# A change to a kernel

A Trainium2 kernel in raw Bass. Each change is traced through the code before it is run; then its result is given, and at the end why.

## The inputs

The reference program's inputs, by name, type and shape:

~~~text
x: float32 [8, 128, 512]
itok_B_9_3973: int32 [8]
condB_codebook: float32 [8]
L0_cond_conv_w: float32 [1, 1, 5]
L0_ffn_w_gate: float32 [1376, 512]
L0_ffn_w_up: float32 [1376, 512]
L0_ffn_w_down: float32 [512, 1376]
L1_cond_weight: float32 [512, 512]
L1_cond_scale_log: float32 [512, 4, 1]
L1_cond_lora_A: float32 [64, 512]
L1_cond_lora_B: float32 [512, 64]
L1_ffn_W_base: float32 [512, 512]
L1_ffn_b_base: float32 [512]
L1_ffn_lora_A: float32 [16, 8, 512]
L1_ffn_lora_B: float32 [16, 512, 8]
L1_ffn_router_W: float32 [16, 512]
L1_ffn_router_b: float32 [16]
L1_ffn_domain_prior: float32 [16]
L1_ffn_active: int32 [4]
~~~

## The kernel

This version passes the check below. Parts that the changes do not touch are left out, as marked.

~~~python
from contextlib import ExitStack
import concourse.bass as bass
from concourse import mybir
F32 = mybir.dt.float32
F32R = mybir.dt.float32r
BF16 = mybir.dt.bfloat16
I16 = mybir.dt.int16
I32 = mybir.dt.int32
ALU = mybir.AluOpType
ACT = mybir.ActivationFunctionType
AX = mybir.AxisListType
P = 128
NB, E, H = 8, 128, 512
F = 1376
KH = H // P
KF = -(-F // P)
FL = F - (KF - 1) * P
CHUNKS = [(0, 464), (464, 464), (928, 448)]
NC = len(CHUNKS)
NCB = 8
NT = NCB - 1
GROUP = 128
RANK0 = 64
LORA0_FACTOR = 32.0 / RANK0
NE, NACT, RK = 16, 4, 8
ZC = NACT * RK
ZL = ZC + NACT
MC = H + ZL
ZS = 3 * ZC + 2
TAPS = 5
SMALL = NCB + TAPS + NB + NACT
NW = float(F * H)
QMAX = 127.0
EPS = 1e-5
WARM_UP = 4
FOLDS_BEFORE_UP = 2
UP_ROUNDED_BY_ACT = 1
DOWN_PARTS = [(0, 3, P), (3, 3, P), (6, 2, P), (8, 2, P), (KF - 1, 1, FL)]
def build(nc, x, small, w_gate_t, w_up_t, w_down_t, cond_w, scale_log, lora0, w_base_t, b_base,
          lora1, router, out):
    with ExitStack() as ctx:
        def sb(name, shape, dt=F32):
            return ctx.enter_context(nc.sbuf_tensor(name, shape, dt))
        def sem(name):
            return ctx.enter_context(nc.semaphore(name))
        bank = [ctx.enter_context(nc.psum_tensor(f"bank{i}", [P, 512], F32)) for i in range(8)]
        bank_hT = [bank[0][:].bitcast(BF16), bank[1][:].bitcast(BF16)]
        bank_down = bank[2]
        bank_xT = bank[3][:].bitcast(BF16)
        bank_zl = bank[3]
        bank_zt = [bank[3], bank[1]]
        bank_zr = bank[0]
        bank_zs = [bank[3], bank[1]]
        bank_m = [bank[7], bank[6], bank[0], bank[1]]
# ... lines 55 to 57 left out
        bank_sel = bank[0]
        bank_b = bank[1]
        bank_conv = bank[3][:, 0:NB]
        bank_total = [bank[3][:, NB:NB + KH], bank[5][:, 0:KH]]
        bank_warm = bank[7]
        bank_g = [bank[4], bank[6]]
        bank_u = [bank[5], bank[7]]
        xs = sb("xs", [P, NB, H])
        raw = [sb("raw_gate_down", [P, KF * H]), sb("raw_up", [P, KH * F])]
        raw_gate = raw[0][:, 0:KH * F].rearrange("p (k f) -> p k f", k=KH)
        raw_up = raw[1][:, :].rearrange("p (k f) -> p k f", k=KH)
        raw_down = raw[0][:, :].rearrange("p (j h) -> p j h", j=KF)
# ... lines 70 to 89 left out
        ident_b = sb("ident_b", [P, P], BF16)
        ones = sb("ones", [P, P])
# ... lines 92 to 123 left out
        b_stack = sb("b_stack", [ZS, H], F32R)
# ... lines 125 to 137 left out
        wsum = sb("wsum", [P, 3, len(DOWN_PARTS)])
        wtot = sb("wtot", [P, 3])
        wscale = sb("wscale", [P, 3])
        winv = sb("winv", [P, 3])
        w127 = sb("w127", [P, 3])
        tern_g = sb("tern_g", [P, KH, F], BF16)
        tern_u = sb("tern_u", [P, KH, F], BF16)
        tern_d = sb("tern_d", [P, KF, H], BF16)
        junk_a = tern_d[:].rearrange("p j h -> p (j h)")[:, 0:4 * H]
        tern_i = sb("tern_i", [P, 2, KH * CHUNKS[0][1]], I16)
        xq_i = lora_sb[:, 0, :].bitcast(I16).rearrange("p (i h) -> p i h", i=2)
        xq_b = lora_sb[:, 1, :].bitcast(BF16).rearrange("p (i h) -> p i h", i=2)
        xq_t = l1a.bitcast(BF16).rearrange("p (i k e) -> p i k e", i=2, k=KH)
        cond_flat = cond[:].rearrange("p k h -> p (k h)")
        silu = cond_flat[:, 0:2 * CHUNKS[0][1]].rearrange("p (i f) -> p i f", i=2)
        res = cond_flat[:, 2 * H:4 * H].rearrange("p (i h) -> p i h", i=2)
        hbuf = [raw[1][:, i * F:(i + 1) * F] for i in range(2)]
        h_i = raw[1][:, 2 * F:3 * F].bitcast(I16).rearrange("p (i f) -> p i f", i=2)
        h_b = raw[1][:, 3 * F:4 * F].bitcast(BF16).rearrange("p (i f) -> p i f", i=2)
# ... lines 157 to 164 left out
        m_h = sb("m_h", [P, KH, MC], F32R)
# ... lines 166 to 177 left out
        zt = diag_h[0:ZS, :, :]
# ... lines 179 to 182 left out
        ld_gate = [sem(f"ld_gate{k}") for k in range(KH)]
        ld_up = [sem(f"ld_up{k}") for k in range(KH)]
        ld_down = [sem(f"ld_down{i}") for i in range(len(DOWN_PARTS))]
        stored = [sem("stored_even"), sem("stored_odd")]
        iota_done = sem("iota_done")
        ident_done = sem("ident_done")
        eps_done = sem("eps_done")
# ... lines 190 to 196 left out
        delta_done = sem("delta_done")
# ... lines 198 to 214 left out
        yexp_done = sem("yexp_done")
        wsum_done = [sem("gsum_done"), sem("usum_done"), sem("dsum_done")]
        wtot_ps = sem("wtot_ps")
        wtot_read = sem("wtot_read")
        winv_done = sem("winv_done")
        tern_int = sem("tern_int")
        tern_out = sem("tern_out")
        fold_ps = sem("fold_ps")
        folds_ps = sem("folds_ps")
        mh_done = sem("mh_done")
        ml_done = sem("ml_done")
        xq_done = sem("xq_done")
        xt_ps = sem("xt_ps")
        xt_done = sem("xt_done")
        gu_ps = sem("gu_ps")
# ... lines 230 to 240 left out
        x1l_done = sem("x1l_done")
# ... lines 242 to 246 left out
        zs_done = sem("zs_done")
        zt_ps = sem("zt_ps")
        zt_done = sem("zt_done")
        y_ps = sem("y_ps")
        res_done = sem("res_done")
        dve_chain = sem("dve_chain")
        def chunk_no(b, c):
            return NC * b + c
        block = ctx.enter_context(nc.Block())
        @block.sync
        def _(sp):
            cond_v = cond_w.rearrange("(k p) h -> p k h", p=P)
            for k in range(KH):
                sp.dma_start(cond[:, k, :], cond_v[:, k, :]).then_inc(ld_cond[k], 16)
            for b in range(NB):
                sp.dma_start(xs[:, b, :], x[b]).then_inc(ld_x[b], 16)
            gate_v = w_gate_t.rearrange("(k p) f -> p k f", p=P)
            up_v = w_up_t.rearrange("(k p) f -> p k f", p=P)
            for k in range(KH):
                sp.dma_start(raw_gate[:, k, :], gate_v[:, k, :]).then_inc(ld_gate[k], 16)
            sp.dma_start(wcat[:, :, 0:H], w_base_t.rearrange("(k p) c -> p k c", p=P)).then_inc(ld_wbase, 16)
            for k in range(KH):
                sp.dma_start(raw_up[:, k, :], up_v[:, k, :]).then_inc(ld_up[k], 16)
            sp.wait_ge(tern_out, NC)
            for i, (j0, n, rows) in enumerate(DOWN_PARTS):
                src = w_down_t[j0 * P:j0 * P + (n - 1) * P + rows, :].rearrange("(j p) h -> p j h", p=rows)
                sp.dma_start(raw_down[0:rows, j0:j0 + n, :], src).then_inc(ld_down[i], 16)
            for b in range(NB):
                sp.wait_ge(res_done, b + 1)
                sp.dma_start(out[b], res[:, b % 2, :]).then_inc(stored[b % 2], 16)
            for i in range(2):
                sp.wait_ge(stored[i], 16 * (NB // 2))
        @block.gpsimd
        def _(pool):
            pool.iota(diff[:], [[-1, P]], 0, 1, allow_small_or_imprecise_dtypes=True).then_inc(iota_done, 1)
            pool.iota(pick[:], [[0, NACT], [-1, RK]], 0, 1, allow_small_or_imprecise_dtypes=True).then_inc(iota_done, 1)
            pool.iota(part[:], [[0, 1]], 0, 1, allow_small_or_imprecise_dtypes=True).then_inc(iota_done, 1)
            pool.memset(sel_er[:], 0.0).then_inc(iota_done, 1)
            pool.iota(t_iota[:], [[1, H]], 0, 0, allow_small_or_imprecise_dtypes=True).then_inc(iota_done, 1)
            pool.memset(ones[:], 1.0).then_inc(iota_done, 1)
            pool.memset(bias_rows[:], 1.0).then_inc(iota_done, 1)
            pool.wait_ge(iota_done, 7)
            pool.memset(bias_rows[:, 0:3 * ZC], 0.0).then_inc(iota_done, 2)
            pool.tensor_scalar(low_row[:], part[:], float(2 * ZC), None, ALU.is_ge).then_inc(rows_done, 1)
            pool.tensor_scalar(tmp_row[:], part[:], float(3 * ZC), None, ALU.is_equal).then_inc(rows_done, 1)
            pool.wait_ge(rows_done, 2)
            pool.tensor_tensor(low_row[:], low_row[:], tmp_row[:], ALU.subtract).then_inc(rows_done, 1)
            pool.wait_ge(rows_done, 3)
            pool.tensor_scalar(sign_row[:], low_row[:], -2.0, 1.0, ALU.mult, ALU.add).then_inc(rows_done, 1)
            pool.tensor_scalar(two_row[:], part[:], float(3 * ZC), 1.0, ALU.is_lt, ALU.add).then_inc(rows_done, 1)
            pool.wait_ge(ld_small, 16)
            pool.tensor_scalar(band[:], diff[:], -2.0, cw[:, 0:1], ALU.is_equal, ALU.mult).then_inc(band_step, 1)
            for i in range(1, TAPS):
                pool.tensor_scalar(band_t[:], diff[:], float(i - 2), cw[:, i:i + 1], ALU.is_equal,
                                   ALU.mult).then_inc(band_step, 1)
                pool.wait_ge(band_step, 2 * i)
                pool.tensor_tensor(band[:], band[:], band_t[:], ALU.add)\
                    .then_inc(band_step if i < TAPS - 1 else band_done, 1)
                if i < TAPS - 1:
                    pool.wait_ge(band_step, 2 * i + 1)
            pool.wait_ge(delta_done, KH)
            for k in range(0, KH, 2):
                pool.wait_ge(value_done, k + 1)
                pool.tensor_tensor(cond[:, k, :], cond[:, k, :], delta[:, k, :], ALU.add).then_inc(weff_done, 1)
        @block.scalar
        def _(act):
# ... lines 313 to 337 left out
            def weight_sum(i, k, src, rows=P):
                n = src.shape[1] * (src.shape[2] if len(src.shape) > 2 else 1)
                dst = junk_a[0:rows, 0:n]
                if k > 0:
                    act.wait_ge(wsum_done[i], k)
                elif i > 0:
                    act.wait_ge(wsum_done[i - 1], KH)
                if len(src.shape) > 2:
                    dst = dst.rearrange("p (j h) -> p j h", j=src.shape[1])
                act.activation(dst, src, ACT.Abs, accum_out=wsum[0:rows, i, k:k + 1]).then_inc(wsum_done[i], 1)
            act.wait_ge(eps_done, 1)
            for k in range(KH):
                act.wait_ge(ld_gate[k], 16)
                weight_sum(0, k, raw_gate[:, k, :])
            act.wait_ge(b_ps, 1)
            act.wait_ge(rows_done, 5)
            act.activation(b_full[:], bank_b[0:ZS, :], ACT.Copy, scale=two_row[0:ZS, :]).then_inc(b_full_done, 1)
            for k in range(KH):
                act.wait_ge(ld_up[k], 16)
                weight_sum(1, k, raw_up[:, k, :])
            act.wait_ge(conv_ps, 1)
            act.activation(yexp[:], bank_conv, ACT.Exp, scale=-1.0).then_inc(yexp_done, 1)
            act.wait_ge(sel_read, 2)
            act.activation(log_prior[:], lg[:, 0, :], ACT.Ln, bias=eps12[:, 0:1]).then_inc(lp_done, 1)
            def m_high(k):
                act.wait_ge(fold_ps, k + 1)
                act.activation(m_h[:, k, 0:H], bank_m[k][:], ACT.Copy).then_inc(mh_done, 1)
            m_high(0)
            m_high(1)
            act.wait_ge(winv_done, 2)
            act.wait_ge(tern_out, NC)
            c = UP_ROUNDED_BY_ACT
            f0, w = CHUNKS[c]
            act.activation(tern_i[:, c % 2, 0:KH * w].rearrange("p (k f) -> p k f", k=KH),
                           raw_up[:, :, f0:f0 + w], ACT.Copy, scale=winv[:, 1:2]).then_inc(tern_int, 1)
            def silu_chunk(b, c):
                n = chunk_no(b, c)
                w = CHUNKS[c][1]
                act.wait_ge(gu_ps, n + 1)
                if n >= 2:
                    act.wait_ge(hmul_done, n - 1)
                act.activation(silu[:, n % 2, 0:w], bank_g[n % 2][:, 0:w], ACT.Silu,
                               scale=s_g[:, b:b + 1]).then_inc(silu_done, 1)
            def hidden_round(b):
                act.wait_ge(hscale_done, b + 1)
                if b >= 2:
                    act.wait_ge(hb_done, b - 1)
                act.activation(h_i[:, b % 2, :], hbuf[b % 2], ACT.Copy,
                               scale=hq[:, b:b + 1]).then_inc(hint_done, 1)
            def hidden_evacuate(b):
                for half, (j0, j1) in enumerate(((0, 6), (6, KF - 1))):
                    act.wait_ge(ht_ps, 2 * b + half + 1)
                    if b >= 2 and half == 0:
                        act.wait_ge(down_ps, b - 1)
                    src = bank_hT[half]
                    if half == 1:
                        act.activation(h_t[0:FL, b % 2, KF - 1, :], src[0:FL, (j1 - j0) * P:(j1 - j0 + 1) * P],
                                       ACT.Copy).then_inc(ht_done, 1)
                    act.activation(h_t[:, b % 2, j0:j1, :],
                                   src[:, 0:(j1 - j0) * P].rearrange("p (j e) -> p j e", e=P),
                                   ACT.Copy).then_inc(ht_done, 1)
            def x1_high(b):
                act.wait_ge(x1t_ps, b + 1)
                act.activation(x1t_h[:, b, :, :], bank_down[:].rearrange("p (k e) -> p k e", k=KH),
                               ACT.Copy).then_inc(x1h_done, 1)
            for b in range(NB + 2):
                if b < NB:
                    silu_chunk(b, 0)
                if b >= 2:
                    x1_high(b - 2)
                if b == 0:
                    m_high(2)
                    m_high(3)
                    act.wait_ge(folds_ps, 1)
                    act.activation(m_h[:, :, H:MC], bank_ms[:, 0:KH * ZL].rearrange("p (k c) -> p k c", k=KH),
                                   ACT.Copy).then_inc(mh_done, 1)
                    for i, (j0, n, rows) in enumerate(DOWN_PARTS):
                        act.wait_ge(ld_down[i], 16)
                        weight_sum(2, i, raw_down[0:rows, j0:j0 + n, :], rows)
                if b < NB:
                    silu_chunk(b, 1)
                if 1 <= b <= NB:
                    hidden_evacuate(b - 1)
                if b < NB:
                    silu_chunk(b, 2)
                    hidden_round(b)
            for half in range(2):
                act.wait_ge(zlt_ps, half + 1)
                act.activation(zlt[:, 4 * half * P:4 * (half + 1) * P], bank_zt[half][0:ZL, :],
                               ACT.Copy).then_inc(zlt_done, 1)
            act.wait_ge(lmax_done, 1)
            act.activation(ex[:], lg[:], ACT.Exp).then_inc(ex_done, 1)
            for i in range(2):
                act.wait_ge(zt_ps, i + 1)
                act.activation(zt[:, 4 * i:4 * i + 4, :], bank_zs[i][0:ZS, :].rearrange("p (b e) -> p b e", b=4),
                               ACT.Copy).then_inc(zt_done, 1)
        @block.tensor
        def _(pe):
            pe.wait_ge(ident_done, 2)
            pe.wait_ge(iota_done, 5)
            for i in range(WARM_UP):
                pe.matmul(bank_warm[:], ident[:], t_iota[:], start=True, stop=True)
            pe.wait_ge(lora_scaled, 1)
            for k in range(KH):
                pe.matmul(bank_delta[k][:], lora_bt[:, k * P:(k + 1) * P], lora_a,
                          start=True, stop=True).then_inc(delta_ps, 1)
            pe.wait_ge(sel_done, 2)
            pe.wait_ge(ld_exp, 48)
            pe.wait_ge(delta_done, 1)
            for k in range(KH):
                pe.matmul(bank_sel[:, k * ZL:k * ZL + ZC], l1a[:, k * P:(k + 1) * P], sel_er[:, 0:ZC],
# ... lines 449 to 451 left out
            for i in range(2):
                mm = pe.matmul(bank_sel[:, KH * ZL + i * NACT:KH * ZL + (i + 1) * NACT], pr_bc[:, i, :],
                               sel_e[:], start=True, stop=True)
            mm.then_inc(sel_ps, 1)
            for t in range(NT):
                pe.wait_ge(diag_done, 2 * (t + 1))
                pe.wait_ge(mask_done, t + 1)
                for k in range(KH):
# ... lines 460 to 462 left out
                    if t == NT - 1:
                        mm.then_inc(cb_ps, 1)
                    elif k == KH - 1:
                        mm.then_inc(mask_used, 1)
            pe.wait_ge(iota_done, 9)
            pe.wait_ge(delta_done, 2)
            pe.matmul(bank_b[0:ZS, :], sel_er[:], l1b, start=True, stop=False)
            pe.matmul(bank_b[0:ZS, :], bias_rows[:], bb[:], start=False, stop=True).then_inc(b_ps, 1)
            def weight_total(i, dst, parts):
                pe.wait_ge(wsum_done[i], parts)
                pe.matmul(dst, ones[:], wsum[:, i, 0:parts], start=True, stop=True).then_inc(wtot_ps, 1)
            def conv():
                pe.wait_ge(band_done, 1)
                pe.wait_ge(ymean_done, 1)
                pe.wait_ge(wtot_read, 1)
                pe.matmul(bank_conv, band[:], ymean[:], start=True, stop=True).then_inc(conv_ps, 1)
            pe.wait_ge(delta_done, KH)
            weight_total(0, bank_total[0], KH)
            pe.wait_ge(weff_done, KH)
            pe.wait_ge(ld_wbase, 16)
            pe.wait_ge(sel_read, 3)
            pe.wait_ge(b_full_done, 1)
            for k in range(KH):
                for o in range(KH):
                    mm = pe.matmul(bank_m[k][:], cond[:, o, k * P:(k + 1) * P], wcat[:, o, 0:H],
                                   start=(o == 0), stop=(o == KH - 1))
                mm.then_inc(fold_ps, 1)
                for o in range(KH):
                    mm = pe.matmul(bank_ms[:, k * ZL:(k + 1) * ZL], cond[:, o, k * P:(k + 1) * P],
                                   wcat[:, o, H:MC], start=(o == 0), stop=(o == KH - 1))
                if k == KH - 1:
                    mm.then_inc(folds_ps, 1)
                if k == 0:
                    conv()
                if k == FOLDS_BEFORE_UP - 1:
                    weight_total(1, bank_total[1], KH)
            def x_transposes(b):
                pe.wait_ge(xq_done, b + 1)
                pe.wait_ge(ident_done, 2)
                if b == 0:
                    pe.wait_ge(yexp_done, 1)
                else:
                    pe.wait_ge(xt_done, b)
                if b == 2:
                    pe.wait_ge(wtot_read, 3)
                for k in range(KH):
                    mm = pe.transpose(bank_xT[:, k * P:(k + 1) * P], xq_b[:, b % 2, k * P:(k + 1) * P],
                                      ident_b[:])
                mm.then_inc(xt_ps, 1)
            def gate_up(b, c):
                n = chunk_no(b, c)
                f0, w = CHUNKS[c]
                if c == 0:
                    pe.wait_ge(xt_done, b + 1)
                if b == 0:
                    pe.wait_ge(tern_out, NC + c + 1)
                if n == 0:
                    pe.wait_ge(wtot_read, 2)
                if n == 1:
                    pe.wait_ge(ml_done, 2)
                if n >= 2:
                    pe.wait_ge(silu_done, n - 1)
                    pe.wait_ge(hmul_done, n - 1)
                for dst, w_t in ((bank_g[n % 2], tern_g), (bank_u[n % 2], tern_u)):
                    for k in range(KH):
                        mm = pe.matmul(dst[:, 0:w], xq_t[:, b % 2, k, :], w_t[:, k, f0:f0 + w],
                                       start=(k == 0), stop=(k == KH - 1))
                mm.then_inc(gu_ps, 1)
# ... lines 531 to 553 left out
            def x1_transposes(b):
                pe.wait_ge(x1_done, b + 1)
                for k in range(KH):
                    mm = pe.transpose(bank_down[:, k * P:(k + 1) * P], xs[:, b, k * P:(k + 1) * P], ident[:])
                mm.then_inc(x1t_ps, 1)
            def z_logits(half):
                b0 = 4 * half
                pe.wait_ge(x1l_done, b0 + 4)
                if half == 0:
                    pe.wait_ge(xt_done, NB)
                else:
                    pe.wait_ge(ht_done, 3 * NB)
                n = 0
                for k in range(KH):
                    for m, a in ((m_h, x1t_h), (m_h, x1t_l), (m_l, x1t_h)):
                        mm = pe.matmul(bank_zt[half][0:ZL, :], m[:, k, H:MC], a[:, b0:b0 + 4, k, :],
                                       start=(n == 0), stop=(n == 3 * KH - 1))
                        n += 1
                mm.then_inc(zlt_ps, 1)
            def z_rows():
                pe.wait_ge(zlt_done, 2)
                for b in range(NB):
                    mm = pe.transpose(bank_zr[:, b * ZL:(b + 1) * ZL], zlt[:, b * P:(b + 1) * P],
                                      ident[0:ZL, 0:ZL])
                mm.then_inc(zl_ps, 1)
            def layer1(b):
                dst = bank[4 + b % 4]
                if b < 4:
                    n = chunk_no(NB - 1, NC - 1) - (1 if b // 2 != (NC * NB - 1) % 2 else 0)
                    pe.wait_ge(silu_done, n + 1)
                    pe.wait_ge(hmul_done, n + 1)
                else:
                    pe.wait_ge(res_done, b - 3)
                pe.wait_ge(x1l_done, b + 1)
                n = 0
                for k in range(KH):
                    for a, m in ((x1t_h, m_h), (x1t_h, m_l), (x1t_l, m_h)):
                        pe.matmul(dst[:], a[:, b, k, :], m[:, k, 0:H], start=(n == 0), stop=False)
                        n += 1
            def experts(b):
                pe.wait_ge(zt_done, b // 4 + 1)
                pe.wait_ge(b_done, 1)
                pe.matmul(bank[4 + b % 4][:], zt[:, b, :], b_stack[:], start=False,
                          stop=True).then_inc(y_ps, 1)
            x_transposes(0)
            for b in range(NB):
                gate_up(b, 0)
                if b == 1:
                    pe.wait_ge(xt_done, 2)
                    weight_total(2, bank_zl[:, 0:len(DOWN_PARTS)], len(DOWN_PARTS))
                if b >= 2:
                    x1_transposes(b - 2)
                gate_up(b, 1)
# ... lines 607 to 619 left out
            layer1(2)
            x1_transposes(last)
            z_logits(0)
            layer1(3)
            z_logits(1)
            z_rows()
            pe.wait_ge(zs_done, 1)
            for b in range(NB):
                mm = pe.transpose(bank_zs[b // 4][0:ZS, (b % 4) * P:(b % 4 + 1) * P], zstack[:, b, :], ident[:])
                if b % 4 == 3:
                    mm.then_inc(zt_ps, 1)
            for b in range(NB):
                if b >= 1 and b + 3 < NB:
                    layer1(b + 3)
                experts(b)
        @block.vector
        def _(dve):
            links = [0]
            def link(ins):
                links[0] += 1
                ins.then_inc(dve_chain, 1)
                dve.wait_ge(dve_chain, links[0])
            dve.memset(wsum[:], 0.0).then_inc(eps_done, 1)
            link(dve.memset(eps12[:], 1e-12))
            dve.wait_ge(iota_done, 1)
# ... lines 645 to 654 left out
            def t(i):
                return th[:, i:i + 1]
# ... lines 657 to 692 left out
            def x_sum(b):
                dve.wait_ge(ld_x[b], 16)
                link(dve.scalar_tensor_tensor(junk[:], t_iota[:], len_f[:, b:b + 1], xs[:, b, :], ALU.is_lt,
                                              ALU.mult, accum_out=ysum[:, b:b + 1]))
            for i in range(NT):
                if i >= 4:
                    dve.wait_ge(mask_used, i - 3)
                dve.tensor_scalar(mask[i % 4], cond[:], t(i), None, ALU.is_gt).then_inc(mask_done, 1)
                if i == 3:
                    dve.wait_ge(sel_ps, 1)
# ... lines 703 to 705 left out
                                    .rearrange("p (i a) -> p i a", i=2)).then_inc(sel_read, 2)
                    x_sum(0)
                    x_sum(1)
            for b in range(2, NB):
                x_sum(b)
            for k in range(KH):
                dve.wait_ge(cb_ps, k + 1)
                v = cond[:, k, :].rearrange("p (g i) -> p g i", g=KH)
                dve.scalar_tensor_tensor(v, bank_cb[k][:].rearrange("p (g i) -> p g i", g=KH), cbn[:, 0:1],
                                         scl[:, k, :].unsqueeze(2).broadcast_to([P, KH, GROUP]),
                                         ALU.add, ALU.mult).then_inc(value_done, 1)
            dve.wait_ge(delta_done, KH)
            dve.wait_ge(value_done, KH)
            for k in range(1, KH, 2):
                dve.tensor_tensor(cond[:, k, :], cond[:, k, :], delta[:, k, :], ALU.add).then_inc(weff_done, 1)
            dve.tensor_tensor(ymean[:], ysum[:], len_r[:], ALU.mult).then_inc(ymean_done, 1)
            def weight_scale(i, src):
                dve.wait_ge(wtot_ps, i + 1)
                dve.tensor_reduce(wtot[:, i:i + 1], src, AX.X, ALU.add).then_inc(wtot_read, 1)
                dve.wait_ge(wtot_read, i + 1)
                link(dve.tensor_scalar(wscale[:, i:i + 1], wtot[:, i:i + 1], 1.0 / NW, EPS, ALU.mult, ALU.max))
                dve.tensor_scalar(w127[:, i:i + 1], wscale[:, i:i + 1], 1.0 / QMAX, None, ALU.mult)
                dve.reciprocal(winv[:, i:i + 1], wscale[:, i:i + 1]).then_inc(winv_done, 1)
                dve.wait_ge(winv_done, i + 1)
            def ternary(i, dst, src, n_before, buf, rows=P, by_act=False):
                n = src.shape[1] * src.shape[2]
                tmp = tern_i[0:rows, buf, 0:n].rearrange("p (k f) -> p k f", k=src.shape[1])
                if by_act:
                    dve.wait_ge(tern_int, 1)
                else:
                    if n_before >= 2:
                        dve.wait_ge(tern_out, n_before - 1)
                    link(dve.tensor_scalar(tmp, src, winv[0:rows, i:i + 1], None, ALU.mult))
                dve.tensor_scalar(dst, tmp, 1.0, -1.0, ALU.min, ALU.max).then_inc(tern_out, 1)
            weight_scale(0, bank_total[0])
            for c, (f0, w) in enumerate(CHUNKS):
                ternary(0, tern_g[:, :, f0:f0 + w], raw_gate[:, :, f0:f0 + w], c, c % 2)
            dve.wait_ge(yexp_done, 1)
            link(dve.tensor_scalar(yexp[:], yexp[:], 1.0, None, ALU.add))
            link(dve.reciprocal(gate[:], yexp[:]))
# ... lines 746 to 751 left out
            def x_dequant(b0, b1):
                dve.tensor_scalar(s_g[:, b0:b1], arow[:, b0:b1], w127[:, 0:1], None, ALU.mult)
                link(dve.tensor_scalar(s_u[:, b0:b1], arow[:, b0:b1], w127[:, 1:2], None, ALU.mult))
# ... lines 755 to 772 left out
            def m_low(k):
                dve.wait_ge(mh_done, k + 1)
                if k < KH:
                    dst, src, high = m_l[:, k, 0:H], bank_m[k][:], m_h[:, k, 0:H]
                else:
                    src = bank_ms[:, 0:KH * ZL].rearrange("p (k c) -> p k c", k=KH)
                    dst, high = m_l[:, :, H:MC], m_h[:, :, H:MC]
                dve.tensor_tensor(dst, src, high.bitcast(F32), ALU.subtract).then_inc(ml_done, 1)
            m_low(0)
            m_low(1)
            weight_scale(1, bank_total[1])
            x_dequant(0, 2)
            for c, (f0, w) in enumerate(CHUNKS):
                ternary(1, tern_u[:, :, f0:f0 + w], raw_up[:, :, f0:f0 + w], NC + c, c % 2,
                        by_act=c == UP_ROUNDED_BY_ACT)
            def x_evacuate(b):
                dve.wait_ge(xt_ps, b + 1)
                if b >= 2:
                    dve.wait_ge(gu_ps, NC * (b - 1))
                dve.tensor_copy(xq_t[:, b % 2, :, :], bank_xT[:, 0:H].rearrange("p (k e) -> p k e", k=KH))\
                    .then_inc(xt_done, 1)
            def hidden_chunk(b, c):
                n = chunk_no(b, c)
                f0, w = CHUNKS[c]
                dve.wait_ge(silu_done, n + 1)
                if c == 0 and b >= 2:
                    dve.wait_ge(hint_done, b - 1)
                if n == 0:
                    dve.wait_ge(tern_out, 2 * NC)
                hs = hbuf[b % 2][:, f0:f0 + w]
                dve.tensor_tensor(hs, bank_u[n % 2][:, 0:w], silu[:, n % 2, 0:w], ALU.mult)\
                    .then_inc(hmul_done, 1)
                dve.wait_ge(hmul_done, n + 1)
                link(dve.tensor_reduce(hmax[:, b % 2, c:c + 1], hs, AX.X, ALU.max, apply_absolute_value=True))
            def hidden_scale(b):
                o = slice(b, b + 1)
                link(dve.tensor_reduce(hred[:, o], hmax[:, b % 2, :], AX.X, ALU.max))
                link(dve.tensor_scalar(harow[:, o], hred[:, o], s_u[:, o], EPS, ALU.mult, ALU.max))
                link(dve.reciprocal(hrec[:, o], harow[:, o]))
                dve.tensor_scalar(hq[:, o], hrec[:, o], QMAX, s_u[:, o], ALU.mult, ALU.mult)\
                    .then_inc(hscale_done, 1)
            def hidden_bf16(b):
                dve.wait_ge(hint_done, b + 1)
                if b >= 2:
                    dve.wait_ge(ht_ps, 2 * (b - 1))
                dve.tensor_copy(h_b[:, b % 2, :], h_i[:, b % 2, :]).then_inc(hb_done, 1)
            def residual(b):
# ... lines 820 to 822 left out
                dve.scalar_tensor_tensor(xs[:, b, :], bank_down[:], s_d[:, o], xs[:, b, :],
                                         ALU.mult, ALU.add).then_inc(x1_done, 1)
            def x1_low(b):
                dve.wait_ge(x1h_done, b + 1)
                dve.tensor_tensor(x1t_l[:, b, :, :], bank_down[:].rearrange("p (k e) -> p k e", k=KH),
                                  x1t_h[:, b, :, :].bitcast(F32), ALU.subtract).then_inc(x1l_done, 1)
            x_evacuate(0)
            for b in range(NB + 2):
                if b < NB:
                    hidden_chunk(b, 0)
                if b == 0:
                    for k in range(2, KH + 1):
                        m_low(k)
                if b == 3:
                    stacked_b()
                if 1 <= b <= NB:
                    hidden_bf16(b - 1)
                if b == 1:
                    weight_scale(2, bank_zl[:, 0:len(DOWN_PARTS)])
                    for i, (j0, n, rows) in enumerate(DOWN_PARTS):
                        ternary(2, tern_d[0:rows, j0:j0 + n, :], raw_down[0:rows, j0:j0 + n, :], 2 * NC + i, i % 2, rows)
                if b >= 2:
                    x1_low(b - 2)
                if b < NB:
                    hidden_chunk(b, 1)
                if b + 1 < NB:
                    x_evacuate(b + 1)
                if b < NB:
                    hidden_chunk(b, 2)
                    hidden_scale(b)
                if 1 <= b <= NB:
# ... lines 854 to 878 left out
            dve.tensor_copy(zstack[:, :, 2 * ZC:3 * ZC], high)
            dve.tensor_tensor(zstack[:, :, ZC:2 * ZC], zz[:], high, ALU.subtract).then_inc(zs_done, 1)
            for b in range(NB):
                dve.wait_ge(y_ps, b + 1)
                if b >= 2:
                    dve.wait_ge(stored[b % 2], 16 * (b // 2))
                dve.tensor_tensor(res[:, b % 2, :], bank[4 + b % 4][:], xs[:, b, :], ALU.add)\
                    .then_inc(res_done, 1)
def kernel(x, itok_B_9_3973, condB_codebook, L0_cond_conv_w, L0_ffn_w_gate, L0_ffn_w_up, L0_ffn_w_down,
           L1_cond_weight, L1_cond_scale_log, L1_cond_lora_A, L1_cond_lora_B, L1_ffn_W_base, L1_ffn_b_base,
           L1_ffn_lora_A, L1_ffn_lora_B, L1_ffn_router_W, L1_ffn_router_b, L1_ffn_domain_prior, L1_ffn_active):
# ... lines 890 to 912 left out
    for name, a in layout.items():
        a = np.ascontiguousarray(a)
        arrays[f"in_{name}"] = a
        args[name] = nc.dram_tensor(f"in_{name}", a.shape, mybir.dt.from_np(a.dtype), kind="ExternalInput").ap()
    args["out"] = nc.dram_tensor("out_x", (NB, E, H), F32, kind="ExternalOutput").ap()
# ... lines 918 to 921 left out
~~~

## The check

Each version is built for the chip and then run in the instruction-level simulator with its race detector on. The run must end, and the outputs must be finite and agree with the reference within bounds. A version can fail by a data race, a semaphore race, a deadlock, NaN or inf, wrong values, a read of memory that it has not written, or a refusal by the build. The simulator fills memory that was never written with NaN and refuses most reads of bytes that still belong to an earlier tile.

## Change 1, to the kernel above

~~~diff
--- before.py
+++ after.py
@@ -33,7 +33,6 @@
 QMAX = 127.0
 EPS = 1e-5
 WARM_UP = 4
-FOLDS_BEFORE_UP = 2
 UP_ROUNDED_BY_ACT = 1
 DOWN_PARTS = [(0, 3, P), (3, 3, P), (6, 2, P), (8, 2, P), (KF - 1, 1, FL)]
 def build(nc, x, small, w_gate_t, w_up_t, w_down_t, cond_w, scale_log, lora0, w_base_t, b_base,
@@ -47,7 +46,6 @@
         bank_hT = [bank[0][:].bitcast(BF16), bank[1][:].bitcast(BF16)]
         bank_down = bank[2]
         bank_xT = bank[3][:].bitcast(BF16)
-        bank_zl = bank[3]
         bank_zt = [bank[3], bank[1]]
         bank_zr = bank[0]
         bank_zs = [bank[3], bank[1]]
@@ -58,10 +56,11 @@
         bank_sel = bank[0]
         bank_b = bank[1]
         bank_conv = bank[3][:, 0:NB]
-        bank_total = [bank[3][:, NB:NB + KH], bank[5][:, 0:KH]]
+        bank_total = [bank[3][:, NB:NB + KH], bank[5][:, 0:KH], bank[5][:, KH:KH + len(DOWN_PARTS)]]
         bank_warm = bank[7]
         bank_g = [bank[4], bank[6]]
         bank_u = [bank[5], bank[7]]
+        bank_y = [bank[i] for i in (4, 5, 6, 7, 2, 0, 4, 5)]
         xs = sb("xs", [P, NB, H])
         raw = [sb("raw_gate_down", [P, KF * H]), sb("raw_up", [P, KH * F])]
         raw_gate = raw[0][:, 0:KH * F].rearrange("p (k f) -> p k f", k=KH)
@@ -150,7 +149,6 @@
         xq_t = l1a.bitcast(BF16).rearrange("p (i k e) -> p i k e", i=2, k=KH)
         cond_flat = cond[:].rearrange("p k h -> p (k h)")
         silu = cond_flat[:, 0:2 * CHUNKS[0][1]].rearrange("p (i f) -> p i f", i=2)
-        res = cond_flat[:, 2 * H:4 * H].rearrange("p (i h) -> p i h", i=2)
         hbuf = [raw[1][:, i * F:(i + 1) * F] for i in range(2)]
         h_i = raw[1][:, 2 * F:3 * F].bitcast(I16).rearrange("p (i f) -> p i f", i=2)
         h_b = raw[1][:, 3 * F:4 * F].bitcast(BF16).rearrange("p (i f) -> p i f", i=2)
@@ -183,7 +181,7 @@
         ld_gate = [sem(f"ld_gate{k}") for k in range(KH)]
         ld_up = [sem(f"ld_up{k}") for k in range(KH)]
         ld_down = [sem(f"ld_down{i}") for i in range(len(DOWN_PARTS))]
-        stored = [sem("stored_even"), sem("stored_odd")]
+        stored = sem("stored")
         iota_done = sem("iota_done")
         ident_done = sem("ident_done")
         eps_done = sem("eps_done")
@@ -273,9 +271,8 @@
                 sp.dma_start(raw_down[0:rows, j0:j0 + n, :], src).then_inc(ld_down[i], 16)
             for b in range(NB):
                 sp.wait_ge(res_done, b + 1)
-                sp.dma_start(out[b], res[:, b % 2, :]).then_inc(stored[b % 2], 16)
-            for i in range(2):
-                sp.wait_ge(stored[i], 16 * (NB // 2))
+                sp.dma_start(out[b], xs[:, b, :]).then_inc(stored, 16)
+            sp.wait_ge(stored, 16 * NB)
         @block.gpsimd
         def _(pool):
             pool.iota(diff[:], [[-1, P]], 0, 1, allow_small_or_imprecise_dtypes=True).then_inc(iota_done, 1)
@@ -349,27 +346,44 @@
             for k in range(KH):
                 act.wait_ge(ld_gate[k], 16)
                 weight_sum(0, k, raw_gate[:, k, :])
+            for k in range(KH):
+                act.wait_ge(ld_up[k], 16)
+                weight_sum(1, k, raw_up[:, k, :])
             act.wait_ge(b_ps, 1)
             act.wait_ge(rows_done, 5)
             act.activation(b_full[:], bank_b[0:ZS, :], ACT.Copy, scale=two_row[0:ZS, :]).then_inc(b_full_done, 1)
-            for k in range(KH):
-                act.wait_ge(ld_up[k], 16)
-                weight_sum(1, k, raw_up[:, k, :])
+            def m_high(k):
+                act.wait_ge(fold_ps, k + 1)
+                act.activation(m_h[:, k, 0:H], bank_m[k][:], ACT.Copy).then_inc(mh_done, 1)
+            for i, (j0, n, rows) in enumerate(DOWN_PARTS):
+                act.wait_ge(ld_down[i], 16)
+                weight_sum(2, i, raw_down[0:rows, j0:j0 + n, :], rows)
+                if i == 1:
+                    m_high(0)
+                    act.wait_ge(winv_done, 2)
+                    act.wait_ge(tern_out, NC)
+                    f0, w = CHUNKS[UP_ROUNDED_BY_ACT]
+                    act.activation(tern_i[:, UP_ROUNDED_BY_ACT % 2, 0:KH * w].rearrange("p (k f) -> p k f", k=KH),
+                                   raw_up[:, :, f0:f0 + w], ACT.Copy, scale=winv[:, 1:2]).then_inc(tern_int, 1)
             act.wait_ge(conv_ps, 1)
             act.activation(yexp[:], bank_conv, ACT.Exp, scale=-1.0).then_inc(yexp_done, 1)
             act.wait_ge(sel_read, 2)
             act.activation(log_prior[:], lg[:, 0, :], ACT.Ln, bias=eps12[:, 0:1]).then_inc(lp_done, 1)
-            def m_high(k):
-                act.wait_ge(fold_ps, k + 1)
-                act.activation(m_h[:, k, 0:H], bank_m[k][:], ACT.Copy).then_inc(mh_done, 1)
-            m_high(0)
             m_high(1)
-            act.wait_ge(winv_done, 2)
-            act.wait_ge(tern_out, NC)
-            c = UP_ROUNDED_BY_ACT
-            f0, w = CHUNKS[c]
-            act.activation(tern_i[:, c % 2, 0:KH * w].rearrange("p (k f) -> p k f", k=KH),
-                           raw_up[:, :, f0:f0 + w], ACT.Copy, scale=winv[:, 1:2]).then_inc(tern_int, 1)
+            m_high(2)
+            act.wait_ge(winv_done, 3)
+            for i, (j0, n, rows) in enumerate(DOWN_PARTS):
+                if i % 2 == 0:
+                    act.wait_ge(tern_out, 2 * NC + max(i - 1, 0))
+                    act.activation(tern_i[0:rows, 0, 0:n * H].rearrange("p (k f) -> p k f", k=n),
+                                   raw_down[0:rows, j0:j0 + n, :], ACT.Copy,
+                                   scale=winv[0:rows, 2:3]).then_inc(tern_int, 1)
+            def x_evacuate(b):
+                act.wait_ge(xt_ps, b + 1)
+                if b >= 2:
+                    act.wait_ge(gu_ps, NC * (b - 1))
+                act.activation(xq_t[:, b % 2, :, :], bank_xT[:, 0:H].rearrange("p (k e) -> p k e", k=KH),
+                               ACT.Copy).then_inc(xt_done, 1)
             def silu_chunk(b, c):
                 n = chunk_no(b, c)
                 w = CHUNKS[c][1]
@@ -400,24 +414,23 @@
                 act.wait_ge(x1t_ps, b + 1)
                 act.activation(x1t_h[:, b, :, :], bank_down[:].rearrange("p (k e) -> p k e", k=KH),
                                ACT.Copy).then_inc(x1h_done, 1)
+            x_evacuate(0)
             for b in range(NB + 2):
                 if b < NB:
                     silu_chunk(b, 0)
                 if b >= 2:
                     x1_high(b - 2)
                 if b == 0:
-                    m_high(2)
                     m_high(3)
                     act.wait_ge(folds_ps, 1)
                     act.activation(m_h[:, :, H:MC], bank_ms[:, 0:KH * ZL].rearrange("p (k c) -> p k c", k=KH),
                                    ACT.Copy).then_inc(mh_done, 1)
-                    for i, (j0, n, rows) in enumerate(DOWN_PARTS):
-                        act.wait_ge(ld_down[i], 16)
-                        weight_sum(2, i, raw_down[0:rows, j0:j0 + n, :], rows)
                 if b < NB:
                     silu_chunk(b, 1)
                 if 1 <= b <= NB:
                     hidden_evacuate(b - 1)
+                if b + 1 < NB:
+                    x_evacuate(b + 1)
                 if b < NB:
                     silu_chunk(b, 2)
                     hidden_round(b)
@@ -434,7 +447,7 @@
         @block.tensor
         def _(pe):
             pe.wait_ge(ident_done, 2)
-            pe.wait_ge(iota_done, 5)
+            pe.wait_ge(iota_done, 6)
             for i in range(WARM_UP):
                 pe.matmul(bank_warm[:], ident[:], t_iota[:], start=True, stop=True)
             pe.wait_ge(lora_scaled, 1)
@@ -453,6 +466,9 @@
                 mm = pe.matmul(bank_sel[:, KH * ZL + i * NACT:KH * ZL + (i + 1) * NACT], pr_bc[:, i, :],
                                sel_e[:], start=True, stop=True)
             mm.then_inc(sel_ps, 1)
+            def weight_total(i, dst, parts):
+                pe.wait_ge(wsum_done[i], parts)
+                pe.matmul(dst, ones[:], wsum[:, i, 0:parts], start=True, stop=True).then_inc(wtot_ps, 1)
             for t in range(NT):
                 pe.wait_ge(diag_done, 2 * (t + 1))
                 pe.wait_ge(mask_done, t + 1)
@@ -464,20 +480,29 @@
                         mm.then_inc(cb_ps, 1)
                     elif k == KH - 1:
                         mm.then_inc(mask_used, 1)
+                if t == NT - 2:
+                    pe.wait_ge(delta_done, KH)
+                    weight_total(0, bank_total[0], KH)
             pe.wait_ge(iota_done, 9)
             pe.wait_ge(delta_done, 2)
             pe.matmul(bank_b[0:ZS, :], sel_er[:], l1b, start=True, stop=False)
             pe.matmul(bank_b[0:ZS, :], bias_rows[:], bb[:], start=False, stop=True).then_inc(b_ps, 1)
-            def weight_total(i, dst, parts):
-                pe.wait_ge(wsum_done[i], parts)
-                pe.matmul(dst, ones[:], wsum[:, i, 0:parts], start=True, stop=True).then_inc(wtot_ps, 1)
             def conv():
                 pe.wait_ge(band_done, 1)
                 pe.wait_ge(ymean_done, 1)
                 pe.wait_ge(wtot_read, 1)
                 pe.matmul(bank_conv, band[:], ymean[:], start=True, stop=True).then_inc(conv_ps, 1)
-            pe.wait_ge(delta_done, KH)
-            weight_total(0, bank_total[0], KH)
+            def x_transposes(b):
+                pe.wait_ge(xq_done, b + 1)
+                pe.wait_ge(ident_done, 2)
+                if b == 0:
+                    pe.wait_ge(yexp_done, 1)
+                else:
+                    pe.wait_ge(xt_done, b)
+                for k in range(KH):
+                    mm = pe.transpose(bank_xT[:, k * P:(k + 1) * P], xq_b[:, b % 2, k * P:(k + 1) * P],
+                                      ident_b[:])
+                mm.then_inc(xt_ps, 1)
             pe.wait_ge(weff_done, KH)
             pe.wait_ge(ld_wbase, 16)
             pe.wait_ge(sel_read, 3)
@@ -493,22 +518,13 @@
                 if k == KH - 1:
                     mm.then_inc(folds_ps, 1)
                 if k == 0:
+                    weight_total(1, bank_total[1], KH)
+                if k == 1:
                     conv()
-                if k == FOLDS_BEFORE_UP - 1:
-                    weight_total(1, bank_total[1], KH)
-            def x_transposes(b):
-                pe.wait_ge(xq_done, b + 1)
-                pe.wait_ge(ident_done, 2)
-                if b == 0:
-                    pe.wait_ge(yexp_done, 1)
-                else:
-                    pe.wait_ge(xt_done, b)
-                if b == 2:
-                    pe.wait_ge(wtot_read, 3)
-                for k in range(KH):
-                    mm = pe.transpose(bank_xT[:, k * P:(k + 1) * P], xq_b[:, b % 2, k * P:(k + 1) * P],
-                                      ident_b[:])
-                mm.then_inc(xt_ps, 1)
+                if k == 2:
+                    pe.wait_ge(wtot_read, 2)
+                    weight_total(2, bank_total[2], len(DOWN_PARTS))
+                    x_transposes(0)
             def gate_up(b, c):
                 n = chunk_no(b, c)
                 f0, w = CHUNKS[c]
@@ -517,7 +533,7 @@
                 if b == 0:
                     pe.wait_ge(tern_out, NC + c + 1)
                 if n == 0:
-                    pe.wait_ge(wtot_read, 2)
+                    pe.wait_ge(wtot_read, 3)
                 if n == 1:
                     pe.wait_ge(ml_done, 2)
                 if n >= 2:
@@ -577,30 +593,28 @@
                                       ident[0:ZL, 0:ZL])
                 mm.then_inc(zl_ps, 1)
             def layer1(b):
-                dst = bank[4 + b % 4]
                 if b < 4:
                     n = chunk_no(NB - 1, NC - 1) - (1 if b // 2 != (NC * NB - 1) % 2 else 0)
                     pe.wait_ge(silu_done, n + 1)
                     pe.wait_ge(hmul_done, n + 1)
+                elif b == 4:
+                    pe.wait_ge(x1l_done, NB)
+                elif b == 5:
+                    pe.wait_ge(zs_done, 1)
                 else:
-                    pe.wait_ge(res_done, b - 3)
+                    pe.wait_ge(res_done, b - 5)
                 pe.wait_ge(x1l_done, b + 1)
                 n = 0
                 for k in range(KH):
                     for a, m in ((x1t_h, m_h), (x1t_h, m_l), (x1t_l, m_h)):
-                        pe.matmul(dst[:], a[:, b, k, :], m[:, k, 0:H], start=(n == 0), stop=False)
+                        pe.matmul(bank_y[b][:], a[:, b, k, :], m[:, k, 0:H], start=(n == 0), stop=False)
                         n += 1
             def experts(b):
                 pe.wait_ge(zt_done, b // 4 + 1)
                 pe.wait_ge(b_done, 1)
-                pe.matmul(bank[4 + b % 4][:], zt[:, b, :], b_stack[:], start=False,
-                          stop=True).then_inc(y_ps, 1)
-            x_transposes(0)
+                pe.matmul(bank_y[b][:], zt[:, b, :], b_stack[:], start=False, stop=True).then_inc(y_ps, 1)
             for b in range(NB):
                 gate_up(b, 0)
-                if b == 1:
-                    pe.wait_ge(xt_done, 2)
-                    weight_total(2, bank_zl[:, 0:len(DOWN_PARTS)], len(DOWN_PARTS))
                 if b >= 2:
                     x1_transposes(b - 2)
                 gate_up(b, 1)
@@ -620,17 +634,18 @@
             layer1(2)
             x1_transposes(last)
             z_logits(0)
+            z_logits(1)
             layer1(3)
-            z_logits(1)
             z_rows()
+            layer1(4)
             pe.wait_ge(zs_done, 1)
             for b in range(NB):
                 mm = pe.transpose(bank_zs[b // 4][0:ZS, (b % 4) * P:(b % 4 + 1) * P], zstack[:, b, :], ident[:])
                 if b % 4 == 3:
                     mm.then_inc(zt_ps, 1)
             for b in range(NB):
-                if b >= 1 and b + 3 < NB:
-                    layer1(b + 3)
+                if b >= 5:
+                    layer1(b)
                 experts(b)
         @block.vector
         def _(dve):
@@ -706,8 +721,30 @@
                                     .rearrange("p (i a) -> p i a", i=2)).then_inc(sel_read, 2)
                     x_sum(0)
                     x_sum(1)
-            for b in range(2, NB):
-                x_sum(b)
+            def weight_scale(i, src):
+                dve.wait_ge(wtot_ps, i + 1)
+                dve.tensor_reduce(wtot[:, i:i + 1], src, AX.X, ALU.add).then_inc(wtot_read, 1)
+                dve.wait_ge(wtot_read, i + 1)
+                link(dve.tensor_scalar(wscale[:, i:i + 1], wtot[:, i:i + 1], 1.0 / NW, EPS, ALU.mult, ALU.max))
+                dve.tensor_scalar(w127[:, i:i + 1], wscale[:, i:i + 1], 1.0 / QMAX, None, ALU.mult)
+                dve.reciprocal(winv[:, i:i + 1], wscale[:, i:i + 1]).then_inc(winv_done, 1)
+                dve.wait_ge(winv_done, i + 1)
+            def ternary(i, dst, src, n_before, buf, rows=P, rounded_by_act=0):
+                n = src.shape[1] * src.shape[2]
+                tmp = tern_i[0:rows, buf, 0:n].rearrange("p (k f) -> p k f", k=src.shape[1])
+                if rounded_by_act:
+                    dve.wait_ge(tern_int, rounded_by_act)
+                else:
+                    if n_before >= 1:
+                        dve.wait_ge(tern_out, n_before)
+                    link(dve.tensor_scalar(tmp, src, winv[0:rows, i:i + 1], None, ALU.mult))
+                dve.tensor_scalar(dst, tmp, 1.0, -1.0, ALU.min, ALU.max).then_inc(tern_out, 1)
+            def ternary_gate(c):
+                f0, w = CHUNKS[c]
+                ternary(0, tern_g[:, :, f0:f0 + w], raw_gate[:, :, f0:f0 + w], c, c % 2)
+            weight_scale(0, bank_total[0])
+            ternary_gate(0)
+            ternary_gate(1)
             for k in range(KH):
                 dve.wait_ge(cb_ps, k + 1)
                 v = cond[:, k, :].rearrange("p (g i) -> p g i", g=KH)
@@ -718,28 +755,14 @@
             dve.wait_ge(value_done, KH)
             for k in range(1, KH, 2):
                 dve.tensor_tensor(cond[:, k, :], cond[:, k, :], delta[:, k, :], ALU.add).then_inc(weff_done, 1)
+            ternary_gate(2)
+            for b in range(2, NB):
+                x_sum(b)
             dve.tensor_tensor(ymean[:], ysum[:], len_r[:], ALU.mult).then_inc(ymean_done, 1)
-            def weight_scale(i, src):
-                dve.wait_ge(wtot_ps, i + 1)
-                dve.tensor_reduce(wtot[:, i:i + 1], src, AX.X, ALU.add).then_inc(wtot_read, 1)
-                dve.wait_ge(wtot_read, i + 1)
-                link(dve.tensor_scalar(wscale[:, i:i + 1], wtot[:, i:i + 1], 1.0 / NW, EPS, ALU.mult, ALU.max))
-                dve.tensor_scalar(w127[:, i:i + 1], wscale[:, i:i + 1], 1.0 / QMAX, None, ALU.mult)
-                dve.reciprocal(winv[:, i:i + 1], wscale[:, i:i + 1]).then_inc(winv_done, 1)
-                dve.wait_ge(winv_done, i + 1)
-            def ternary(i, dst, src, n_before, buf, rows=P, by_act=False):
-                n = src.shape[1] * src.shape[2]
-                tmp = tern_i[0:rows, buf, 0:n].rearrange("p (k f) -> p k f", k=src.shape[1])
-                if by_act:
-                    dve.wait_ge(tern_int, 1)
-                else:
-                    if n_before >= 2:
-                        dve.wait_ge(tern_out, n_before - 1)
-                    link(dve.tensor_scalar(tmp, src, winv[0:rows, i:i + 1], None, ALU.mult))
-                dve.tensor_scalar(dst, tmp, 1.0, -1.0, ALU.min, ALU.max).then_inc(tern_out, 1)
-            weight_scale(0, bank_total[0])
+            weight_scale(1, bank_total[1])
             for c, (f0, w) in enumerate(CHUNKS):
-                ternary(0, tern_g[:, :, f0:f0 + w], raw_gate[:, :, f0:f0 + w], c, c % 2)
+                ternary(1, tern_u[:, :, f0:f0 + w], raw_up[:, :, f0:f0 + w], NC + c, c % 2,
+                        rounded_by_act=1 if c == UP_ROUNDED_BY_ACT else 0)
             dve.wait_ge(yexp_done, 1)
             link(dve.tensor_scalar(yexp[:], yexp[:], 1.0, None, ALU.add))
             link(dve.reciprocal(gate[:], yexp[:]))
@@ -780,17 +803,11 @@
                 dve.tensor_tensor(dst, src, high.bitcast(F32), ALU.subtract).then_inc(ml_done, 1)
             m_low(0)
             m_low(1)
-            weight_scale(1, bank_total[1])
             x_dequant(0, 2)
-            for c, (f0, w) in enumerate(CHUNKS):
-                ternary(1, tern_u[:, :, f0:f0 + w], raw_up[:, :, f0:f0 + w], NC + c, c % 2,
-                        by_act=c == UP_ROUNDED_BY_ACT)
-            def x_evacuate(b):
-                dve.wait_ge(xt_ps, b + 1)
-                if b >= 2:
-                    dve.wait_ge(gu_ps, NC * (b - 1))
-                dve.tensor_copy(xq_t[:, b % 2, :, :], bank_xT[:, 0:H].rearrange("p (k e) -> p k e", k=KH))\
-                    .then_inc(xt_done, 1)
+            weight_scale(2, bank_total[2])
+            for i, (j0, n, rows) in enumerate(DOWN_PARTS):
+                ternary(2, tern_d[0:rows, j0:j0 + n, :], raw_down[0:rows, j0:j0 + n, :], 2 * NC + i, i % 2,
+                        rows, rounded_by_act=2 + i // 2 if i % 2 == 0 else 0)
             def hidden_chunk(b, c):
                 n = chunk_no(b, c)
                 f0, w = CHUNKS[c]
@@ -826,8 +843,9 @@
                 dve.wait_ge(x1h_done, b + 1)
                 dve.tensor_tensor(x1t_l[:, b, :, :], bank_down[:].rearrange("p (k e) -> p k e", k=KH),
                                   x1t_h[:, b, :, :].bitcast(F32), ALU.subtract).then_inc(x1l_done, 1)
-            x_evacuate(0)
             for b in range(NB + 2):
+                if 1 <= b <= NB:
+                    hidden_bf16(b - 1)
                 if b < NB:
                     hidden_chunk(b, 0)
                 if b == 0:
@@ -835,19 +853,10 @@
                         m_low(k)
                 if b == 3:
                     stacked_b()
-                if 1 <= b <= NB:
-                    hidden_bf16(b - 1)
-                if b == 1:
-                    weight_scale(2, bank_zl[:, 0:len(DOWN_PARTS)])
-                    for i, (j0, n, rows) in enumerate(DOWN_PARTS):
-                        ternary(2, tern_d[0:rows, j0:j0 + n, :], raw_down[0:rows, j0:j0 + n, :], 2 * NC + i, i % 2, rows)
                 if b >= 2:
                     x1_low(b - 2)
                 if b < NB:
                     hidden_chunk(b, 1)
-                if b + 1 < NB:
-                    x_evacuate(b + 1)
-                if b < NB:
                     hidden_chunk(b, 2)
                     hidden_scale(b)
                 if 1 <= b <= NB:
@@ -880,10 +889,7 @@
             dve.tensor_tensor(zstack[:, :, ZC:2 * ZC], zz[:], high, ALU.subtract).then_inc(zs_done, 1)
             for b in range(NB):
                 dve.wait_ge(y_ps, b + 1)
-                if b >= 2:
-                    dve.wait_ge(stored[b % 2], 16 * (b // 2))
-                dve.tensor_tensor(res[:, b % 2, :], bank[4 + b % 4][:], xs[:, b, :], ALU.add)\
-                    .then_inc(res_done, 1)
+                dve.tensor_tensor(xs[:, b, :], bank_y[b][:], xs[:, b, :], ALU.add).then_inc(res_done, 1)
 def kernel(x, itok_B_9_3973, condB_codebook, L0_cond_conv_w, L0_ffn_w_gate, L0_ffn_w_up, L0_ffn_w_down,
            L1_cond_weight, L1_cond_scale_log, L1_cond_lora_A, L1_cond_lora_B, L1_ffn_W_base, L1_ffn_b_base,
            L1_ffn_lora_A, L1_ffn_lora_B, L1_ffn_router_W, L1_ffn_router_b, L1_ffn_domain_prior, L1_ffn_active):
~~~

### Trace

1. Hunks in order.
- FOLDS_BEFORE_UP and bank_zl go.
- bank_total gains bank 5 columns 4:9. bank_y = banks 4,5,6,7,2,0,4,5.
- res goes. `stored` becomes one semaphore, and SP stores from xs.
- ACT: the up sums come before b_full. The down sums, three down roundings and x_evacuate are now here, and m_high(0), (1) and (2) are reordered.
- PE: the first iota_done wait is now 6. The tail layer1 calls are reordered.
- DVE: gate ternaries 0 and 1 come before the values, and gate 2 and x_sums 2 to 7 come after them. Up and down ternaries precede the main loop, hidden_bf16 leads each trip, and the result is added into xs.

2. Is `ones` ready for weight_total(0), now ahead of `pe.wait_ge(iota_done, 9)`? Pool increments in order: diff, pick, part, sel_er, t_iota, ones. The sixth is `pool.memset(ones[:], 1.0)`, and PE opens with `wait_ge(iota_done, 6)`. That covers it.

3. Can the wait at t == 5 block? PE waits for delta_done 4 and wsum_done[0] 4. The mask_used increment for t=5 is issued before it, so even a diagonal for t=6 that needs six mask_used gets them. DVE mask 6 needs only mask_used 3. The diagonals are partly left out. ACT's gate sums need ld_gate, which SP issues without a wait. Nothing printed makes a cycle.

4. Does weight_total(0), with start=True in bank 3, clear bits of the open cb groups? The Trainium skill's PSUM page says a first matmul clears a whole bank for the quadrants written. The bank_cb line is left out. The old code wrote bank 3 with no wait on DVE's cb reads, which would have overwritten columns 8:12 of any cb group there. bank_delta is guarded by delta_done 4. So the printed waits put cb outside bank 3.

5. Bank 5. weight_total(1) follows weff_done 4, so the values have been read. weight_total(2) waits wtot_read 2, which is DVE's reduce of columns 0:4. gate_up n=0, whose bank_u[0] is bank 5, waits wtot_read 3. All three users are in a chain.

6. Bank 3. conv waits wtot_read 1. x_transposes(0) waits yexp_done 1, after ACT's Exp. Each later transpose waits xt_done b, now given by ACT's copy. z_logits(0) waits xt_done 8. The dropped `wtot_read, 3` wait at b == 2 protected bank_zl only, which no longer exists.

7. Start-up, is there a cycle?
- DVE scale 0, gate 0, gate 1, values, weff, gate 2: tern_out = 3. SP then loads the down parts over raw_gate. ACT's gate sums had finished before wtot_ps 1.
- ACT: up sums, b_full (b_ps is ahead of the folds), down sums 0 and 1, m_high(0) after fold 0, then winv_done 2. DVE's scale 1 needs wtot_ps 2, issued by PE after fold 0 from the finished up sums. tern_int = 1.
- DVE up 0, 1, 2: tern_out = 6, then it waits yexp. ACT finishes down sums 2 to 4, then waits conv_ps. PE conv needs ymean, which DVE did before scale 1.
- DVE quantises (partly left out), m_low(0), m_low(1) after mh_done 2, then scale 2. PE gives wtot_ps 3 after the down sums and before the wait on xq_done 1.
- ACT m_high(2) needs fold_ps 3, incremented before PE's waits in k == 2. Then winv_done 3.
The chain runs through.

8. Down rounding. ACT waits for i=0,2,4 are tern_out 6, 7, 9. Buffer 0 was last read by up 2 (6), down 0 (7), down 2 (9), which match exactly. DVE waits tern_int 2, 3, 4 for i=0,2,4. Odd parts use buffer 1 after tern_out 7 and 9; its earlier reader was up chunk 1 at count 5. The largest part is 3*512 = 1536 of 1856 elements, and the last uses 96 rows with winv[0:96]. For up chunk 1, ACT writes buffer 1 after count 3, beyond gate 1 at count 2.

9. tern_d serves as junk_a for the Abs sums. DVE's first write there follows winv_done 3, hence wsum_done[2] = 5. wsum was zeroed whole before, so rows 96:128 of the last part add zero.

10. x_evacuate on ACT. Before the loop: xt_ps 1, then gate_up(0,0) gets xt_done 1. Trip b: after silu(b,1) and hidden_evacuate(b-1), it waits xt_ps b+2. PE gate_up(b,2) needs silu_done 3b+1, already given by silu(b,0). The old DVE performed the same evacuation before hidden_chunk(b,2), so x_transposes(b+1) cannot have depended on that product. For b+1=4, gu_ps 9 covers gate_up(2,2), the last reader of that xq_t slot. The last call is b+1=7.

11. Did x_quantise rely on DVE having met xt_ps? It is partly left out. A slot for b+2 needs the transposes of b finished. gate_up(b,0) waits xt_done b+1, and DVE's hidden chunks follow through gu_ps and silu_done. The order survives transitively for calls late in trip b.

12. hidden_bf16(b-1) first in trip b waits hint_done b, from ACT's hidden_round(b-1), whose hscale_done b came in DVE's previous trip. At b=2 the h_b slot is fresh; at b=3 it waits ht_ps 2, transposes of 0. No wait points forward. m_low still takes mh_done 1..5 in the order 0,1,2,3,small.

13. Tail. layer1(4) writes bank 2 after x1l_done 8; DVE's x1_low(7) itself waited for ACT's copy, so both readers are past. z_rows writes bank 0 after the ht_done 24 wait in z_logits(1). layer1(5) waits zs_done 1; DVE's routing lines are left out, though bank 0's values feed zstack. The zstack transposes use banks 3 and 1, not open groups. layer1(6) and (7) reuse banks 4 and 5 after res_done 1 and 2. Each experts(b) finds its group opened: 0 to 4 beforehand, 5 to 7 in the loop.

14. Output. DVE adds one PSUM and one SBUF input into xs in place, which is legal. Its PE readers ended with x1_transposes(7). SP waits res_done b+1, then stores; 8 stores give 128, and the only wait is 16*8, so no partial count is consulted.

15. Gate ternaries 0 and 1 now run while PE may still read mask slot 2 for t=6. tern_g, tern_i and raw_gate are separate printed tensors. The definition of mask is left out, as is that of x_sum's junk, so an overlap cannot be settled from the print. The stricter `wait_ge(tern_out, n_before)` only adds order.

16. No printed line yields a fault. The riskiest new access is ACT's rounding into tern_i buffer 0, closed by `act.wait_ge(tern_out, 2 * NC + max(i - 1, 0))`. The remaining doubt is aliasing in omitted lines, which would show as a data race. The forecast is a pass.

Verdict before the run: it passes the check (chance of passing: 79 in 100).

### Result

The version passed the check.

## Why change 1 passed

A near version failed with a data race:

~~~text
RaceCondition: Single-core race (core 0)
READ(ones) without proper synchronization with prior op WRITE(ones) which is Pool instruction #11, but this READ is only synchronized with Pool instructions through #10.
Prior Instruction I-103 :  PL Memset out=[dt.float32@ones_set:[[128, 128], [1, 128]]] mode=Const constant=1065353216  update:S[iota_done]++1
Current Instruction I-514 :  PE Matmult wait:S[gsum_done]>=4 out=[dt.float32@bank3_set+8:[[512, 128], [1, 4]]] in=[dt.float32@wsum_set:[[15, 128], [1, 4]], dt.float32@ones_set:[[128, 128], [1, 128]]] start_tensor_calc=True stop_tensor_calc=True tile_size=(128, 128) tile_position=(0, 0)  update:S[wtot_ps]++1
~~~

From that version to this one:

~~~diff
--- before.py
+++ after.py
@@ -448,5 +448,5 @@
         def _(pe):
             pe.wait_ge(ident_done, 2)
-            pe.wait_ge(iota_done, 5)
+            pe.wait_ge(iota_done, 6)
             for i in range(WARM_UP):
                 pe.matmul(bank_warm[:], ident[:], t_iota[:], start=True, stop=True)
~~~

The change moves `weight_total(0, bank_total[0], KH)` into the mask loop, under `if t == NT - 2:`. Its matmul reads `ones[:]`. In the kernel before the change that call stood after `pe.wait_ge(iota_done, 9)`, and that wait covered the memset of `ones`. At the new place that wait comes later on PE.

Pool increments iota_done in the order diff, pick, part, sel_er, t_iota, ones, so count 5 ends at t_iota and count 6 includes ones. The opening `pe.wait_ge(iota_done, 6)` therefore keeps the moved read right. The waits beside the read, delta_done and wsum_done[0], are not shown to carry the order: wsum comes from ACT, whose printed lines up to the gate sums never wait for ones (`act.wait_ge(rows_done, 5)` comes after them).

The near version differs only in `pe.wait_ge(iota_done, 5)`. Its message names the pair: I-103, the Memset of ones (Pool #11), and I-514, the Matmult that writes bank3 at +8 and waits gsum_done>=4. That is weight_total(0) on `bank[3][:, NB:NB + KH]`. PE was synchronised only through Pool #10, which the increment order makes the t_iota write.

The deciding rule, that a reader on another engine must wait for a count that includes the write unless its other waits carry the order, comes from the code and the message.

The trace in hindsight. The forecast was right. Step 2 decided it: ones is the sixth increment and PE opens with a wait for 6. Recounts agree: down rounding waits for 6, 7 and 9, 1536 of 1856 elements fit, ht_done reaches 24, and stores sum to 128.

Step 16 ranked the tern_i rounding as riskiest, while the near run shows that the early read of ones hangs on one count.

Steps 3, 4, 11, 13 and 15 rested partly on left-out lines: diagonals, bank_cb, x_quantise, the routing part, and mask with junk. Step 4 placed cb outside bank 3 by inference from the old code. For the checker the pass settles these doubts, and the aliasing doubt in step 16; it settles nothing about the chip.

To carry over. When a matmul is moved ahead of a semaphore wait, count for each operand which increment covers its producer, and check that a wait still ahead of the matmul reaches that count.
